# A change to a kernel

A Trainium2 kernel in raw Bass. Each change is traced through the code before it is run; then its result is given, and at the end why.

## The inputs

From the reference program:

~~~python
kernel_name = 'mk_adaln_d1_jaxref_r8_d32ec3'
_drawn_inputs = setup_inputs
def setup_inputs(seed: int=0):
    np.random.seed(seed)
    _w = jnp.asarray
    def _L0_attn_setup():
        import jax, jax.numpy as jnp
        import numpy as np
        DIM = 128
        NUM_HEADS = 16
        DIM_HEAD = 64
        INNER = NUM_HEADS * DIM_HEAD
        def rotate_half(t):
            x1, x2 = jnp.split(t, 2, axis=-1)
            return jnp.concatenate([-x2, x1], axis=-1)
        def rope_pos(n, d, dtype=jnp.float32):
            inv_freq = 1.0 / 10000.0 ** (jnp.arange(0, d, 2, dtype=jnp.float32) / d)
            freqs = jnp.arange(n, dtype=jnp.float32)[:, None] * inv_freq[None, :]
            return jnp.concatenate([freqs, freqs], axis=-1).astype(dtype)
        def apply_rope(pos, t):
            return t * jnp.cos(pos) + rotate_half(t) * jnp.sin(pos)
        key = jax.random.key(seed)
        k1, k2, k3, k4 = jax.random.split(key, 4)
        b, n = (2, 256)
        x = jax.random.normal(k1, (b, n, DIM), dtype=jnp.float32)
        s = DIM ** (-0.5)
        Wq = jax.random.normal(k2, (DIM, INNER), dtype=jnp.float32) * s
        Wkv = jax.random.normal(k3, (DIM, 2 * DIM_HEAD), dtype=jnp.float32) * s
        Wo = jax.random.normal(k4, (INNER, DIM), dtype=jnp.float32) * INNER ** (-0.5)
        return {'x': x, 'Wq': Wq, 'Wkv': Wkv, 'Wo': Wo}
    _L0_attn_in = _L0_attn_setup()
    def _L0_ffn_setup():
        import jax, jax.numpy as jnp
        import numpy as np
        TOP_K = 2
        N_EXPERTS = 8
        key = jax.random.key(seed)
        k1, k2, k3, k4 = jax.random.split(key, 4)
        B, C, L, O, E = (8, 512, 128, 128, N_EXPERTS)
        scale = 1.0 / np.sqrt(L)
        return {'x': jax.random.normal(k1, (B, C, L), dtype=jnp.float32), 'gate_w': jax.random.normal(k2, (E, L), dtype=jnp.float32) * scale, 'expert_w': jax.random.normal(k3, (E, O, L), dtype=jnp.float32) * scale, 'expert_b': jax.random.normal(k4, (E, O), dtype=jnp.float32) * scale}
    _L0_ffn_in = _L0_ffn_setup()
    _L0_c = _w((lambda *s: np.random.randn(*s).astype(np.float32) * 0.05)(2, 128))
    _L0_wmod = _w((lambda *s: np.random.randn(*s).astype(np.float32) * 0.05)(128, 6 * 128) * 128 ** (-0.5))
    _d = {'L0_attn_x': _L0_attn_in['x'], 'L0_attn_Wq': _L0_attn_in['Wq'], 'L0_attn_Wkv': _L0_attn_in['Wkv'], 'L0_attn_Wo': _L0_attn_in['Wo'], 'L0_ffn_gate_w': _L0_ffn_in['gate_w'], 'L0_ffn_expert_w': _L0_ffn_in['expert_w'], 'L0_ffn_expert_b': _L0_ffn_in['expert_b'], 'L0_c': _L0_c, 'L0_wmod': _L0_wmod}
    _x0 = _d['L0_attn_x']
    _d['L0_attn_x'] = jax.random.normal(jax.random.fold_in(jax.random.key(seed), 1), (2, 1024, 128), dtype=_x0.dtype)
    del _x0
    return _d
def setup_inputs(seed=0):
    import zlib
    import numpy as np
    out = dict(_drawn_inputs(seed))
    spreads = {}
    factors = {'L0_ffn_expert_b': 6.066}
    for name, (base, spread) in spreads.items():
        noise = np.random.default_rng([zlib.crc32(name.encode()), seed]).standard_normal(out[name].shape)
        drawn = base * np.exp(spread * noise) if base else spread * noise
        out[name] = jnp.asarray(drawn.astype(out[name].dtype))
    for name, factor in factors.items():
        out[name] = (out[name] * factor).astype(out[name].dtype)
    return out
~~~

## The kernel

This version passes the check below. Parts that the changes do not touch are left out, as marked.

~~~python
import numpy as np
import concourse.bass as bass
from concourse import mybir
from contextlib import ExitStack
B, N, DIM = 2, 1024, 128
HEADS, DH = 16, 64
HALF = DH // 2
EXPERTS, TOPK = 8, 2
T = 128
TILES = N // T
PAIRS = HEADS // 2
STEPS = PAIRS * B
TOTAL = TILES * STEPS
BANK = 512
SCALE = float(DH) ** -0.5
EPS = 1e-5
MASKED = 3.0e38
SA, CA, GA, SB, CB, GB = range(6)
LOOPS = ((2, 8), (10, 14))
def blocks(j):
    return j + 1
def uses(j):
    return 1 if blocks(j) <= 4 else 2
def first_part(j):
    return blocks(j) if uses(j) == 1 else min(blocks(j) - 2, 4)
ACT_ALONE = 1
ROWS_BY_VECTOR = 2
def stages(j, step):
    table = {
        0: [("kv", j + 1)],
        1: [("wo", j - 1), ("comb_T", j - 2)],
        9: [("norm2_T", j - 1), ("k_T", j + 1)],
        14: [("norm1_T", j + 2), ("router", j - 1)],
        15: [("bias", j - 2)],
    }
    if j == 0:
        table[0] = [("kv", 1), ("q_second", 0)]
    return [(name, t) for name, t in table.get(step, []) if 0 <= t < TILES]
HEAD = [("norm1_T", 0), ("kv", 0), ("q_first", 0), ("k_T", 0), ("norm1_T", 1)]
TAIL = [("comb_T", TILES - 2), ("bias", TILES - 2), ("norm2_T", TILES - 1), ("router", TILES - 1),
        ("comb_T", TILES - 1), ("bias", TILES - 1)]
FILLS = {"norm1_T": (0, 1), "kv": (0, 1), "q_first": (1, 1), "q_second": (1, 1), "k_T": (1, 0),
         "wo": (1, 0), "norm2_T": (0, 1), "router": (1, 0), "comb_T": (0, 1),
         "bias": (1, 0)}
def ledger():
    a, b = 1, 0
    at_step, at_stage = {}, {}
    def stage(name, t):
        nonlocal a, b
        at_stage[name, t] = (a, b)
        a, b = a + FILLS[name][0], b + FILLS[name][1]
    for name, t in HEAD:
        stage(name, t)
# ... lines 54 to 62 left out
AT_STEP, AT_STAGE = ledger()
RSTD = {(1, 0): 1, (1, 1): 2}
# ... lines 65 to 70 left out
def added(t, n):
    return n + (t * (STEPS + B) + B)
def summed_before(t, expert, b):
    return ((t - (TILES - 2)) * EXPERTS + expert) * B + b
def bank_counts(j, step):
    if isinstance(step, tuple):
        step, first = step
        a, b = AT_STEP[j, first]
        return (step - first) * uses(j) + a, (step - first) * uses(j) + b
    return AT_STEP[j, step]
def plan(j):
    steps, at = [], 0
    for first, end in LOOPS:
        steps += list(range(at, first)) + [(first, end)]
        at = end
    return steps + list(range(at, STEPS))
def score_chunks(j):
    width = blocks(j) * T
    if width % BANK == T and width > BANK:
        return T, [(0, BANK - T), (BANK - T, width)]
    return 0, [(c, min(c + BANK, width)) for c in range(0, width, BANK)]
def build(nc, x, wq, wkv, wo, gate, expert_w, expert_b, c_t, wmod,
          cos_q, sin_q, cos_k, sin_k, ident, mask, out):
    f32, f32r, bf16, u32 = mybir.dt.float32, mybir.dt.float32r, mybir.dt.bfloat16, mybir.dt.uint32
    ALU, ACT, AX = mybir.AluOpType, mybir.ActivationFunctionType, mybir.AxisListType
    ctx = ExitStack()
    with ctx:
        def sb(name, shape, dt=f32):
            return ctx.enter_context(nc.sbuf_tensor(name, shape, dt))
        def bank(name, shape):
            return ctx.enter_context(nc.psum_tensor(name, shape, f32))
        def sem(name):
            return ctx.enter_context(nc.semaphore(name))
        x_sb = sb("x_sb", [T, B, TILES, DIM])
        wq_sb = sb("wq_sb", [DIM, HEADS * DH])
        wkv_sb = sb("wkv_sb", [DIM, 2 * DH])
# ... lines 107 to 109 left out
        eb_sb = sb("eb_sb", [EXPERTS, DIM])
        wmod_sb = sb("wmod_sb", [DIM, 6 * DIM])
        c_sb = sb("c_sb", [DIM, B])
        cosq_sb, sinq_sb, cosk_sb, sink_sb = (sb(n, [T, TILES, DH]) for n in ("cosq", "sinq", "cosk", "sink"))
        ident_sb = sb("ident_sb", [T, T])
# ... lines 115 to 152 left out
        P = [sb(f"P{i}", [T, N]) for i in range(2)]
        PT = [[sb(f"PT{i}{h}", [T, N]) for h in range(2)] for i in range(2)]
# ... lines 155 to 162 left out
        neg_top = sb("neg_top", [T, B])
        e_sorted = sb("e_sorted", [T, B, 8])
        e_sum = sb("e_sum", [T, B])
        e_rec = sb("e_rec", [T, B])
        top_idx = sb("top_idx", [T, B, 8], u32)
        top_idx_f = sb("top_idx_f", [T, B, 8])
        top_w = sb("top_w", [T, B, TOPK])
        comb_k = sb("comb_k", [T, B, TOPK, EXPERTS])
        comb = [sb(f"comb{i}", [T, B, EXPERTS]) for i in range(2)]
        combT = sb("combT", [EXPERTS, B, T])
        y = [sb(f"y{b}", [T, DIM]) for b in range(B)]
        y_last = [sb(f"y_last{b}", [T, DIM]) for b in range(B)]
        y_gated = [sb(f"y_gated{b}", [T, DIM]) for b in range(B)]
        out_sb = [sb(f"out_sb{b}", [T, DIM]) for b in range(B)]
        S = [bank(f"S{h}", [T, N]) for h in range(2)]
        bankA = bank("bankA", [T, BANK])
        bankB = bank("bankB", [T, BANK])
        o_ps = bank("o_ps", [T, BANK])
        q_ps = bank("q_ps", [T, BANK])
        o_out, o_query, o_expert = (o_ps[:, i * T:(i + 1) * T] for i in range(3))
        def last_bank(t, half, b):
            if t == TILES - 1:
                return S[b][:, half * BANK:(half + 1) * BANK]
            return (S[half][:, BANK:2 * BANK], (o_ps, q_ps)[half][:])[b]
        def halves_swapped(columns):
            (pitch, parts), (_, n) = columns.ap
            return bass.AP(tensor=columns.tensor, offset=columns.offset + HALF,
                           ap=[[pitch, parts], [DH, n // DH], [-HALF, 2], [1, HALF]])
        loaded = {n: sem(f"loaded_{n}") for n in ("x0", "x1", "mod", "tables0", "tables", "consts", "mask", "w", "late")}
        gates_full = sem("gates_full")
        gates_read = sem("gates_read")
        masks_ready = sem("masks_ready")
        halves_ready = sem("halves_ready")
        consts_ready = sem("consts_ready")
        silu_exp = sem("silu_exp")
        silu_ready = sem("silu_ready")
        stats_ready = sem("stats_ready")
        rstd_ready = sem("rstd_ready")
        normed1_ready = sem("normed1_ready")
        normed2_ready = sem("normed2_ready")
        fullA, fullB = sem("fullA"), sem("fullB")
        freeA, freeB = sem("freeA"), sem("freeB")
# ... lines 205 to 216 left out
        least_ready = [sem("least_even"), sem("least_odd")]
        probs = [sem("probs_even"), sem("probs_odd")]
        o_full = sem("o_full")
        o_free = sem("o_free")
        recips_ready = sem("recips_ready")
        rows_ready = sem("rows_ready")
        cols_ready = sem("cols_ready")
        wo_last = sem("wo_last")
        attn_last = sem("attn_last")
        x1_last = sem("x1_last")
        products = sem("products")
        summed = sem("summed")
        finishing = sem("finishing")
        out_last = sem("out_last")
        x1_ready = sem("x1_ready")
        sorted_ready = sem("sorted_ready")
        router_exp = sem("router_exp")
        comb_ready = sem("comb_ready")
        y_added = sem("y_added")
        y_ready = sem("y_ready")
        out_ready = sem("out_ready")
        stored = sem("stored")
        dve_link, pool_link = sem("dve_link"), sem("pool_link")
        block = ctx.enter_context(nc.Block())
        @block.sync
        def _(sp):
            x_v = x.rearrange("b (j p) d -> p b j d", p=T)
            for b in range(B):
                sp.dma_start(x_sb[:, b, 0:2, :], x_v[:, b, 0:2, :]).then_inc(loaded["x0"], 16)
            sp.dma_start(ident_sb[:], ident).then_inc(loaded["consts"], 16)
            sp.dma_start(wkv_sb[:], wkv).then_inc(loaded["w"], 16)
            tables = [(dst, src.rearrange("(j p) d -> p j d", p=T)) for dst, src in
                      ((cosk_sb, cos_k), (sink_sb, sin_k), (cosq_sb, cos_q), (sinq_sb, sin_q))]
            for dst, src in tables:
                sp.dma_start(dst[:, 0:1, :], src[:, 0:1, :]).then_inc(loaded["tables0"], 16)
            sp.dma_start(wq_sb[:], wq).then_inc(loaded["w"], 16)
            sp.dma_start(mask_sb[:], mask).then_inc(loaded["mask"], 16)
            for dst, src in tables:
                sp.dma_start(dst[:, 1:TILES, :], src[:, 1:TILES, :]).then_inc(loaded["tables"], 16)
            for b in range(B):
                sp.dma_start(x_sb[:, b, 2:TILES, :], x_v[:, b, 2:TILES, :]).then_inc(loaded["x1"], 16)
            sp.dma_start(wo_sb[:], wo.rearrange("(h p) d -> p h d", p=2 * DH)).then_inc(loaded["late"], 16)
            sp.dma_start(we_sb[:], expert_w).then_inc(loaded["late"], 16)
            sp.dma_start(gate_sb[:], gate).then_inc(loaded["late"], 16)
            sp.dma_start(eb_sb[:], expert_b).then_inc(loaded["late"], 16)
            def feed(j, hp, b, s):
                if not (isinstance(s, int) and s < 2):
                    sp.wait_ge(q_turned, s - 1)
                sp.dma_start(q_feed[b][:].bitcast(f32).rearrange("p h d -> p (h d)"),
                             q_split[:, j % 2, b].bitcast(f32).rearrange("p n h s d -> p (n h s d)")
                             [:, bass.ds(hp * 4 * DH, 4 * DH)]).then_inc(q_fed[b], 16)
            def store(t):
                for b in range(B):
                    if t == TILES - 1:
                        sp.wait_ge(out_last, b + 1)
                    else:
                        sp.wait_ge(out_ready, B * t + b + 1)
                    sp.dma_start(out[b, t * T:(t + 1) * T, :], (y_last if t == TILES - 1 else out_sb)[b][:]).then_inc(stored, 16)
            for j in range(TILES):
                if j >= 1:
                    sp.wait_ge(q_ready, (j - 1) * STEPS + 2)
                for b in range(B):
                    if j == 0:
                        sp.wait_ge(wide_ready, b + 1)
                    feed(j, 0, b, j * STEPS + b)
                if j >= 1:
                    sp.wait_ge(q_ready, (j - 1) * STEPS + PAIRS)
                with sp.Fori(1, PAIRS // 2) as hp:
                    for b in range(B):
                        feed(j, hp, b, hp * 2 + (j * STEPS + b))
                if j == 0:
                    sp.wait_ge(wide_ready, 4)
                else:
                    sp.wait_ge(q_ready, j * STEPS)
                with sp.Fori(PAIRS // 2, PAIRS) as hp:
                    for b in range(B):
                        feed(j, hp, b, hp * 2 + (j * STEPS + b))
                if j >= 3:
                    store(j - 3)
            for t in range(TILES - 3, TILES):
                store(t)
            sp.wait_ge(stored, 16 * B * TILES)
        @block.tensor
        def _(pe):
            def fill(free, count):
                if not (isinstance(count, int) and count < 1):
                    pe.wait_ge(free, count)
# ... lines 304 to 349 left out
            def product_read(j, step):
                if isinstance(step, int) and step == 0:
                    if j >= 3:
                        pe.wait_ge(y_added, added(j - 3, STEPS))
                elif j >= 2:
                    pe.wait_ge(y_added, step + added(j - 2, 0))
# ... lines 356 to 370 left out
            def pv(j, step, b):
                a_count, b_count = bank_counts(j, step)
                pe.wait_ge(freeA, a_count + uses(j))
                pe.wait_ge(freeB, b_count + uses(j))
                nb = blocks(j)
                for k in range(nb):
                    for h in range(2):
                        last = nc.tensor.matmul(o_out[h * DH:(h + 1) * DH, :], v_sb[:, b, k, :],
                                                PT[b][h][:, k * T:(k + 1) * T],
                                                start=(k == 0), stop=(k == nb - 1))
                last.then_inc(o_full, 1)
            def stage(name, t):
# ... lines 383 to 425 left out
                elif name == "router":
                    nb_ = AT_STAGE["norm2_T", t][1]
                    pe.wait_ge(freeB, nb_ + 1)
                    fill(freeA, a)
                    for i in range(B):
                        last = nc.tensor.matmul(bankA[:, i * EXPERTS:(i + 1) * EXPERTS], h2T[:, t % 2, i, :], gate_sb[:],
                                                start=True, stop=True)
                    last.then_inc(fullA, 1)
                elif name == "comb_T":
                    pe.wait_ge(comb_ready, t + 1)
                    fill(freeB, b)
                    for i in range(B):
                        last = nc.tensor.transpose(bankB[0:EXPERTS, i * T:(i + 1) * T], comb[t % 2][:, i, :], ident_sb[:])
                    last.then_inc(fullB, 1)
                elif name == "bias":
                    pe.wait_ge(freeB, AT_STAGE["comb_T", t][1] + 1)
                    fill(freeA, a)
                    for i in range(B):
                        last = nc.tensor.matmul(bankA[:, i * DIM:(i + 1) * DIM], combT[:, i, :], eb_sb[:],
                                                start=True, stop=True)
                    last.then_inc(fullA, 1)
            def last_products(t, half, b):
                if t == TILES - 2 and half == 1 and b == 1:
                    pe.wait_ge(cols_ready, TOTAL)
                if t == TILES - 1 and half == 1:
                    pe.wait_ge(summed, summed_before(t - 1, 4 * b + 3, 0) + 1)
                nc.tensor.matmul(last_bank(t, half, b), h2T[:, t % 2, b, :], we_sb[:, half * BANK:(half + 1) * BANK],
                                 start=True, stop=True).then_inc(products, 1)
            def last_projection(b, first, end):
                pe.wait_ge(o_free, TOTAL - 2)
                for hp in range(first, end):
                    last = nc.tensor.matmul(S[b][:, 0:DIM], oT[(TILES - 1) % 2][:, b, hp, :], wo_sb[:, hp, :],
                                            start=(hp == 0), stop=(hp == PAIRS - 1))
                if end == PAIRS:
                    last.then_inc(wo_last, 1)
            def one_step(j, step, at, hp, b, prev, nxt):
                s = step + j * STEPS
                queries(s + 2, b)
                for h in range(2):
                    if nxt is not None:
                        qk(nxt, s + 1, 1 - b, h)
                    turn_probs(j, s, at, h)
                    if h == 0 and isinstance(s, int) and s == TOTAL - 1:
                        last_projection(0, 0, PAIRS - 1)
                side_work(j, s, step, hp, b, prev is None)
                if prev is not None:
                    pv(prev[0], prev[1], 1 - b)
            pe.wait_ge(silu_ready, 1)
            for n, m in enumerate((SA, CA, SB, CB)):
                last = nc.tensor.matmul(bankA[:, n * B:(n + 1) * B], wmod_sb[:, m * DIM:(m + 1) * DIM],
                                        silu[:, 2, :], start=True, stop=True)
            last.then_inc(fullA, 1)
            pe.wait_ge(loaded["consts"], 16)
            pe.wait_ge(loaded["w"], 32)
            for name, t in HEAD[:-1]:
                stage(name, t)
                if name == "q_first":
                    for n, m in enumerate((GA, GB)):
                        for i in range(B):
                            last = nc.tensor.matmul(S[1][:, (n * B + i) * DIM:(n * B + i + 1) * DIM],
                                                    silu_rows[:, i, :], wmod_sb[:, m * DIM:(m + 1) * DIM],
                                                    start=True, stop=True)
                    last.then_inc(gates_full, 1)
            queries(0, 0)
            queries(1, 1)
            ka, kb = AT_STAGE["k_T", 0]
            pe.wait_ge(freeA, ka + 1)
            pe.wait_ge(masks_ready, 1)
# ... lines 494 to 497 left out
            for j in range(TILES):
                for step in plan(j):
# ... lines 500 to 507 left out
                    if step == STEPS - 1 and nxt is not None:
                        pe.wait_ge(freeA, AT_STAGE["k_T", nxt][0] + 1)
                    one_step(j, step, step, step // 2, step % 2, prev, nxt)
                    if step == 0 and j == 1:
                        pe.wait_ge(loaded["late"], 64)
                    for name, t in stages(j, step):
                        stage(name, t)
# ... lines 515 to 525 left out
            for b in range(B):
                last_products(TILES - 2, 0, b)
            last_products(TILES - 2, 1, 0)
            stage(*TAIL[2])
            last_products(TILES - 2, 1, 1)
            stage(*TAIL[3])
            pe.wait_ge(attn_last, B)
            for b in range(B):
                last_products(TILES - 1, 0, b)
            last_products(TILES - 1, 1, 0)
            stage(*TAIL[4])
            last_products(TILES - 1, 1, 1)
            stage(*TAIL[5])
        @block.scalar
        def _(act):
            act.dma_start(c_sb[:], c_t).then_inc(loaded["mod"], 16)
            act.dma_start(wmod_sb[:], wmod).then_inc(loaded["mod"], 16)
            def turn_queries(s, b):
                exact = isinstance(s, int)
                act.wait_ge(q_turned, s + 1)
                if not (exact and s < 3):
                    nc.scalar.copy(recip_cols[1 - b][:], q_ps[:, 2 * T:3 * T]).then_inc(cols_ready, 1)
                if not (exact and s >= TOTAL):
                    nc.scalar.copy(qT[b][:].rearrange("p h t -> p (h t)"), q_ps[:, 0:2 * T]).then_inc(qT_ready, 1)
            def keep_probs(j, s, at, b, h):
                a, bc = bank_counts(j, at)
                if uses(j) == 1 and h == 1:
                    if j < ACT_ALONE:
                        act.wait_ge(fullB, bc + 1)
                        if not (isinstance(s, int) and s < 2):
                            act.wait_ge(o_full, s)
                        nc.scalar.copy(PT[b][h][:, 0:blocks(j) * T], bankB[:, 0:blocks(j) * T]).then_inc(freeB, 1)
                    return
                cols = first_part(j) * T
                act.wait_ge(fullA, a + (h + 1))
                if not (isinstance(s, int) and s < 2):
                    act.wait_ge(o_full, s)
                nc.scalar.copy(PT[b][h][:, 0:cols], bankA[:, 0:cols]).then_inc(freeA, 1)
            def exponential(j, s, b, h, turned):
                act.wait_ge(least_ready[h], s + 1)
                if turned is not None:
                    act.wait_ge(*turned)
                width, at = blocks(j) * T, score_chunks(j)[0]
                nc.scalar.activation(P[h][:, 0:width], S[h][:, at:at + width], ACT.Exp,
                                     bias=least[:, h:h + 1], scale=-1.0,
                                     accum_out=sums[b][:, h:h + 1]).then_inc(probs[h], 1)
            def one_step(j, step, at, b, nxt):
# ... lines 573 to 575 left out
                for h in range(2):
                    keep_probs(j, s, at, b, h)
                    if nxt is not None:
# ... lines 579 to 582 left out
                        if not (isinstance(s, int) and s < 1):
                            act.wait_ge(recips_ready, s)
                        exponential(nxt, s + 1, 1 - b, h, turned)
            def stage(name, t):
                a, b = AT_STAGE[name, t]
                if name == "norm1_T":
                    act.wait_ge(fullB, b + 1)
                    if t == 0:
                        act.wait_ge(freeA, 1)
                    for i in range(B):
                        last = nc.scalar.activation(h1T[:, t % 2, i, :], bankB[:, i * T:(i + 1) * T], ACT.Identity,
                                                    bias=mod_cols[:, 0, i:i + 1], scale=mod_cols[:, 1, i:i + 1])
                    last.then_inc(freeB, 1)
                elif name == "norm2_T":
                    act.wait_ge(fullB, b + 1)
                    for i in range(B):
                        last = nc.scalar.activation(h2T[:, t % 2, i, :], bankB[:, i * T:(i + 1) * T], ACT.Identity,
                                                    bias=mod_cols[:, 2, i:i + 1], scale=mod_cols[:, 3, i:i + 1])
                    last.then_inc(freeB, 1)
                elif name == "q_first":
                    wide_highs(0)
                elif name == "router":
                    act.wait_ge(sorted_ready, t + 1)
                    for i in range(B):
                        last = nc.scalar.activation(e_sorted[:, i, :], sorted_l[:, i, :], ACT.Exp,
                                                    bias=neg_top[:, i:i + 1], accum_out=e_sum[:, i:i + 1])
                    last.then_inc(router_exp, 1)
                elif name == "k_T":
                    act.wait_ge(fullA, a + 1)
                    nc.scalar.copy(k_stack[:, :, :, t * T:(t + 1) * T],
                                   bankA[:].rearrange("p (s b t) -> p s b t", s=2, b=B)).then_inc(freeA, 1)
            def wide_highs(c):
                for i in range(B):
                    act.wait_ge(wide_sum, 2 * c + i + 1)
                    nc.scalar.copy(q_split[:, 0, i, 4 * c:4 * c + 4, :, 0, :].rearrange("p n h d -> p (n h) d"),
                                   wide_cos[:, i]).then_inc(wide_high, 1)
            act.wait_ge(halves_ready, 1)
            nc.scalar.activation(warm[:], minus_half[:], ACT.Exp)
            act.wait_ge(loaded["mod"], 32)
            nc.scalar.activation(silu[:, 0, :], c_sb[:], ACT.Exp, scale=-1.0).then_inc(silu_exp, 1)
            act.wait_ge(loaded["consts"], 16)
            nc.scalar.copy(ident_bf[:], ident_sb[:])
            nc.scalar.copy(ident_r[:], ident_sb[:])
            for name, t in HEAD[:-1]:
                stage(name, t)
                if name == "kv":
                    act.wait_ge(loaded["mask"], 16)
                    nc.scalar.copy(mask_bf[:], mask_sb[:]).then_inc(masks_ready, 1)
            turn_queries(0, 0)
            turn_queries(1, 1)
            for h in range(2):
# ... lines 634 to 639 left out
                            for b in range(B):
                                one_step(j, hp * 2 + b, (hp * 2 + b, step[0]), b, j)
                        continue
                    nxt = j if step < STEPS - 1 else (j + 1 if j + 1 < TILES else None)
                    one_step(j, step, step, step % 2, nxt)
                    for name, t in stages(j, step):
                        stage(name, t)
                    if step == 1 and j == 0:
                        wide_highs(1)
            turn_queries(TOTAL + 2, 0)
            for name, t in TAIL:
                stage(name, t)
        @block.vector
        def _(dve):
            links = [0]
            def link(ins):
                links[0] += 1
                ins.then_inc(dve_link, 1)
                dve.wait_ge(dve_link, links[0])
            def smallest(j, s, h):
                dve.wait_ge(scores[h], s + 1)
                width, at = blocks(j) * T, score_chunks(j)[0]
                nc.vector.tensor_reduce(least[:, h:h + 1], S[h][:, at:at + width], AX.X, ALU.min)\
                    .then_inc(least_ready[h], 1)
            def keep_probs(j, s, at, b, h):
                _, bc = bank_counts(j, at)
                if (uses(j) == 1 and h == 0) or j < ACT_ALONE:
                    return
                first = 0 if uses(j) == 1 else first_part(j)
                cols = (blocks(j) - first) * T
                dve.wait_ge(fullB, bc + 1 if uses(j) == 1 else bc + (h + 1))
                if not (isinstance(s, int) and s < 2):
                    dve.wait_ge(o_full, s)
                nc.vector.tensor_copy(PT[b][h][:, first * T:first * T + cols], bankB[:, 0:cols]).then_inc(freeB, 1)
            def reciprocals(j, s, b):
                dve.wait_ge(probs[1], s + 1)
                if not (isinstance(s, int) and s < 2):
                    dve.wait_ge(rows_ready, s - 1)
                nc.vector.reciprocal(recips[b][:], sums[b][:]).then_inc(recips_ready, 1)
                if j < ROWS_BY_VECTOR:
                    dve.wait_ge(recips_ready, s + 1)
                    nc.vector.tensor_copy(recip_rows[b][:], recips[b][:].unsqueeze(2).to_broadcast([T, 2, DH]))\
                        .then_inc(rows_ready, 1)
            def expert(j, step, hp, b):
                dve.wait_ge(y_added, step + (added(j - 2, 0) - 1))
                nc.vector.scalar_tensor_tensor(out=y[b][:], in0=o_expert, scalar=comb[j % 2][:, b, bass.ds(hp, 1)],
                                               in1=y[b][:], op0=ALU.mult, op1=ALU.add).then_inc(y_added, 1)
            def later(j):
                return uses(j) == 2
            def one_step(j, step, at, hp, b, nxt, prev, prev_hp, before):
                s = step + j * STEPS
                for h in range(2):
                    if nxt is not None:
                        smallest(nxt, s + 1, h)
                    keep_probs(j, s, at, b, h)
                    if h == 0 and before is not None:
                        expert(*before)
                    if h == 0:
                        reciprocals(j, s, b)
                outputs(j, step, s, hp, b, prev, prev_hp)
# ... lines 700 to 713 left out
            def norm_stats(tiles, stats_, mean_var_):
                for i in range(B):
                    last = nc.vector.bn_stats(stats_[:, i, :], tiles[:, i, :])
                link(last)
                for i in range(B):
                    last = nc.vector.bn_aggr(mean_var_[:, i, :], stats_[:, i, :])
                last.then_inc(stats_ready, 1)
            def normalise(tiles, dst, mean_var_, rstd_, ready):
                for i in range(B):
                    last = nc.vector.tensor_scalar(dst[:, i, :], tiles[:, i, :], mean_var_[:, i, 0:1],
                                                   rstd_[:, i:i + 1], ALU.subtract, ALU.mult)
                last.then_inc(ready, 1)
            def norm1_stats(t):
                if t < TILES:
                    norm_stats(x_sb[:, :, t, :], stats, mean_var)
            def norm1(t):
                if t < TILES:
                    dve.wait_ge(rstd_ready, RSTD[1, t])
                    if t >= 1:
                        dve.wait_ge(fullB, AT_STAGE["norm1_T", t - 1][1] + 1)
                    normalise(x_sb[:, :, t, :], normed1, mean_var, rstd, normed1_ready)
            def norm2_stats(t):
                dve.wait_ge(x1_ready, t + 1)
                norm_stats(x_sb[:, :, t, :], stats2, mean_var2)
            def norm2(t):
                dve.wait_ge(rstd_ready, RSTD[2, t])
                normalise(x_sb[:, :, t, :], normed2, mean_var2, rstd2, normed2_ready)
            def rope(columns, dst_cos, dst_sin, cos, sin, heads):
                nc.vector.tensor_tensor(dst_cos, columns.rearrange("p (h d) -> p h d", d=DH),
                                        cos.unsqueeze(1).to_broadcast([T, heads, DH]), ALU.mult)
                return nc.vector.tensor_tensor(
                    dst_sin.rearrange("p h (x d) -> p h x d", x=2), halves_swapped(columns),
                    sin.rearrange("p (x d) -> p x d", x=2).unsqueeze(1).to_broadcast([T, heads, 2, HALF]), ALU.mult)
            def wide_low(c, i):
                dve.wait_ge(wide_high, 2 * c + i + 1)
                heads = q_split[:, 0, i, 4 * c:4 * c + 4]
                nc.vector.tensor_tensor(heads[:, :, :, 1, :].rearrange("p n h d -> p (n h) d"), wide_cos[:, i],
                                        heads[:, :, :, 0, :].rearrange("p n h d -> p (n h) d").bitcast(f32),
                                        ALU.subtract).then_inc(wide_ready, 1)
            def stage(name, t):
                a, b = AT_STAGE[name, t]
                if name == "kv":
                    dve.wait_ge(fullB, b + 1)
                    kv = bankB[:, 0:B * 2 * DH].rearrange("p (b d) -> p b d", b=B)
                    nc.vector.tensor_copy(v_sb[:, :, t, :], kv[:, :, DH:2 * DH])
                    if t >= 1:
                        dve.wait_ge(k_ready, t)
                    for i in range(B):
                        last = rope(bankB[:, i * 2 * DH:i * 2 * DH + DH], k_cos[:, i:i + 1], k_sin[:, i:i + 1],
                                    cosk_sb[:, t, :], sink_sb[:, t, :], 1)
                    last.then_inc(freeB, 1)
                elif name in ("q_first", "q_second"):
                    c = int(name == "q_second")
                    for i, (bank_, full, free, count) in enumerate(((bankA, fullA, freeA, a), (bankB, fullB, freeB, b))):
                        dve.wait_ge(full, count + 1)
                        if c == 1:
                            dve.wait_ge(wide_ready, i + 1)
                        rope(bank_[:], wide_cos[:, i], wide_sin[:, i], cosq_sb[:, 0, :], sinq_sb[:, 0, :], 8)\
                            .then_inc(free, 1)
                    if c == 0:
                        for i in range(B):
                            wide_low(0, i)
                elif name == "wo":
                    dve.wait_ge(fullA, a + 1)
                    nc.vector.tensor_tensor(attn[:], bankA[:, 0:B * DIM].rearrange("p (b d) -> p b d", b=B),
                                            gates[:, 0], ALU.mult).then_inc(freeA, 1)
                elif name == "router":
                    dve.wait_ge(fullA, a + 1)
                    nc.vector.tensor_copy(logits[:], bankA[:, 0:B * EXPERTS].rearrange("p (b e) -> p b e", b=B))\
                        .then_inc(freeA, 1)
                    dve.wait_ge(freeA, a + 1)
                    for i in range(B):
                        last = nc.vector.max(sorted_l[:, i, :], logits[:, i, :])
                    link(last)
                    nc.vector.tensor_scalar(neg_top[:], sorted_l[:, :, 0], -1.0, None, ALU.mult).then_inc(sorted_ready, 1)
                    for i in range(B):
                        last = nc.vector.max_index(top_idx[:, i, :], sorted_l[:, i, :], logits[:, i, :])
                    link(last)
                    link(nc.vector.tensor_copy(top_idx_f[:], top_idx[:]))
                elif name == "comb_T":
                    dve.wait_ge(fullB, b + 1)
                    nc.vector.tensor_copy(combT[:], bankB[0:EXPERTS, 0:B * T].rearrange("p (b t) -> p b t", b=B))\
                        .then_inc(freeB, 1)
                elif name == "bias":
                    dve.wait_ge(fullA, a + 1)
                    if t < TILES - 2:
                        dve.wait_ge(y_added, added(t, STEPS - (1 if later(t + 2) and t + 2 < TILES - 1 else 0)))
                        for i in range(B):
                            last = nc.vector.tensor_tensor(y[i][:], y[i][:], bankA[:, i * DIM:(i + 1) * DIM], ALU.add)
                    else:
                        for i in range(B):
                            last = nc.vector.tensor_copy(y[i][:], bankA[:, i * DIM:(i + 1) * DIM])
                    last.then_inc(freeA, 1)
                    dve.wait_ge(freeA, a + 1)
            def sum_products(t, first, end):
                for e in range(first, end):
                    for i in range(B):
                        n = summed_before(t, e, i)
                        if e % 4 == 0:
                            dve.wait_ge(products, (t - (TILES - 2)) * 4 + e // 4 * B + i + 1)
                        to = (y if t == TILES - 2 else y_last)[i]
                        column = last_bank(t, e // 4, i)[:, e % 4 * DIM:(e % 4 + 1) * DIM]
                        weight = comb[t % 2][:, i, e:e + 1]
                        if t == TILES - 1 and e == 0:
                            ins = nc.vector.tensor_scalar(to[:], column, weight, None, ALU.mult)
                        else:
                            if n >= B:
                                dve.wait_ge(summed, n - 1)
                            ins = nc.vector.scalar_tensor_tensor(out=to[:], in0=column, scalar=weight, in1=to[:],
                                                                 op0=ALU.mult, op1=ALU.add)
                        ins.then_inc(summed, 1)
            def gate_y(t, i):
                if t >= 1:
                    dve.wait_ge(out_ready, B * (t - 1) + i + 1)
                nc.vector.tensor_tensor(y_gated[i][:], y[i][:], gates[:, 1, i, :], ALU.mult).then_inc(y_ready, 1)
            def top_weights(t):
                dve.wait_ge(router_exp, t + 1)
                link(nc.vector.reciprocal(e_rec[:], e_sum[:]))
                link(nc.vector.tensor_tensor(top_w[:], e_sorted[:, :, 0:TOPK],
                                             e_rec[:].unsqueeze(2).to_broadcast([T, B, TOPK]), ALU.mult))
                for i in range(B):
                    for k in range(TOPK):
                        last = nc.vector.tensor_scalar(comb_k[:, i, k, :], iota_sb[:], top_idx_f[:, i, k:k + 1],
                                                       top_w[:, i, k:k + 1], ALU.is_equal, ALU.mult)
                link(last)
            def combine_weights(t):
                if t >= 2:
                    dve.wait_ge(y_ready, B * (t - 1))
                    dve.wait_ge(fullB, AT_STAGE["comb_T", t - 2][1] + 1)
                nc.vector.tensor_tensor(comb[t % 2][:], comb_k[:, :, 0, :], comb_k[:, :, 1, :], ALU.add).then_inc(comb_ready, 1)
                dve.wait_ge(comb_ready, t + 1)
# ... lines 845 to 867 left out
            def s_last(j, step):
                return j * STEPS + step == TOTAL - 1
            def gate_rows(part):
                g = gate_tmp[:, 2, :]
                if part == 0:
                    link(nc.vector.tensor_scalar(gate_tmp[:, 0, :], g, -1.0, None, ALU.mult))
                    link(nc.vector.tensor_tensor(gate_tmp[:, 1, :], g, gate_tmp[:, 0, :], ALU.max))
                elif part == 1:
                    link(nc.vector.tensor_scalar(gate_tmp[:, 1, :], gate_tmp[:, 1, :], 0.25, None, ALU.max))
                    link(nc.vector.tensor_scalar(gate_tmp[:, 0, :], g, 0.0, 2.0, ALU.is_ge, ALU.mult))
                else:
                    link(nc.vector.tensor_scalar(gate_tmp[:, 0, :], gate_tmp[:, 0, :], -1.0, None, ALU.add))
                    link(nc.vector.tensor_tensor(gates[:].rearrange("p g b d -> p (g b d)"), gate_tmp[:, 0, :],
                                                 gate_tmp[:, 1, :], ALU.mult))
            for j in range(TILES):
                for step in plan(j):
# ... lines 884 to 916 left out
                    if step == 0 and j == 0:
                        dve.wait_ge(loaded["x1"], 16 * B)
                        dve.wait_ge(consts_ready, 1)
                    if step == 8 and j >= 1:
# ... lines 921 to 938 left out
            def last_attention(i):
                tile_ = x_sb[:, i, TILES - 1, :]
                dve.wait_ge(wo_last, i + 1)
                nc.vector.tensor_tensor(attn[:, i, :], S[i][:, 0:DIM], gates[:, 0, i, :], ALU.mult)\
                    .then_inc(attn_last, 1)
                dve.wait_ge(attn_last, i + 1)
                nc.vector.tensor_tensor(tile_, tile_, attn[:, i, :], ALU.add).then_inc(x1_last, 1)
                dve.wait_ge(x1_last, i + 1)
                link(nc.vector.bn_stats(stats2[:, i, :], tile_))
                ins = nc.vector.bn_aggr(mean_var2[:, i, :], stats2[:, i, :])
                if i == B - 1:
                    ins.then_inc(stats_ready, 1)
# ... lines 951 to 953 left out
            combine_weights(TILES - 2)
            outputs(TILES - 1, STEPS, TOTAL, None, 0, TILES - 1, PAIRS - 1)
            stage(*TAIL[0])
            last_attention(1)
            stage(*TAIL[1])
            norm2(TILES - 1)
            sum_products(TILES - 2, 0, 4)
            stage(*TAIL[3])
            sum_products(TILES - 2, 4, 6)
            top_weights(TILES - 1)
            combine_weights(TILES - 1)
            sum_products(TILES - 2, 6, EXPERTS)
            dve.wait_ge(summed, summed_before(TILES - 1, 0, 0))
            for i in range(B):
                gate_y(TILES - 2, i)
            sum_products(TILES - 1, 0, 4)
            stage(*TAIL[4])
            sum_products(TILES - 1, 4, EXPERTS)
            dve.wait_ge(summed, summed_before(TILES, 0, 0))
            dve.wait_ge(fullA, AT_STAGE["bias", TILES - 1][0] + 1)
            for i in range(B):
                nc.vector.tensor_tensor(y_last[i][:], y_last[i][:], bankA[:, i * DIM:(i + 1) * DIM], ALU.add)\
                    .then_inc(finishing, 1)
            for i in range(B):
                dve.wait_ge(finishing, i + 1)
                nc.vector.tensor_tensor(y_last[i][:], y_last[i][:], gates[:, 1, i, :], ALU.mult).then_inc(finishing, 1)
            for i in range(B):
                dve.wait_ge(finishing, B + i + 1)
                nc.vector.tensor_tensor(y_last[i][:], y_last[i][:], x_sb[:, i, TILES - 1, :], ALU.add)\
                    .then_inc(out_last, 1)
        @block.gpsimd
        def _(pool):
            links = [0]
            def link(ins):
                links[0] += 1
                ins.then_inc(pool_link, 1)
                pool.wait_ge(pool_link, links[0])
            def inverse_deviation(count, mean_var_, var_eps_, rstd_):
                pool.wait_ge(stats_ready, count)
                link(nc.gpsimd.tensor_scalar(var_eps_[:], mean_var_[:, :, 1], EPS, None, ALU.add))
                nc.gpsimd.tensor_tensor(rstd_[:], var_eps_[:], minus_half[:], ALU.pow).then_inc(rstd_ready, 1)
            def keys(t):
                pool.wait_ge(freeB, AT_STAGE["kv", t][1] + 1)
                if t >= 1:
                    pool.wait_ge(fullA, AT_STAGE["k_T", t - 1][0] + 1)
                link(nc.gpsimd.tensor_tensor(k_cos[:], k_cos[:], k_sin[:], ALU.add))
                nc.gpsimd.tensor_copy(k_split[:, :, 2, :], k_cos[:])
                link(nc.gpsimd.tensor_copy(k_split[:, :, 0, :], k_cos[:]))
                nc.gpsimd.tensor_tensor(k_split[:, :, 1, :], k_cos[:], k_split[:, :, 0, :].bitcast(f32),
                                        ALU.subtract).then_inc(k_ready, 1)
            def wide_queries(c):
                for i in range(B):
                    a, b = AT_STAGE[("q_first", "q_second")[c], 0]
                    pool.wait_ge((freeA, freeB)[i], (a, b)[i] + 1)
                    nc.gpsimd.tensor_tensor(wide_cos[:, i], wide_cos[:, i], wide_sin[:, i], ALU.add).then_inc(wide_sum, 1)
            def query_pair(j, step, hp, b):
                n = step + (j * STEPS + 1)
                pool.wait_ge(rope_parts, n)
                nc.gpsimd.tensor_tensor(rope_cos[:, b], rope_cos[:, b], rope_sin[:, b], ALU.add).then_inc(rope_sum, 1)
                pair = q_split[:, (j + 1) % 2, b, bass.ds(hp, 1)]
                pool.wait_ge(rope_sum, n)
                nc.gpsimd.tensor_copy(pair[:, :, :, 0, :], rope_cos[:, b].unsqueeze(1)).then_inc(rope_high, 1)
                pool.wait_ge(rope_high, n)
                nc.gpsimd.tensor_tensor(pair[:, :, :, 1, :], rope_cos[:, b].unsqueeze(1),
                                        pair[:, :, :, 0, :].bitcast(f32), ALU.subtract).then_inc(q_ready, 1)
            def rows(s, b):
                pool.wait_ge(recips_ready, s + 1)
                if not (isinstance(s, int) and s < 2):
                    pool.wait_ge(o_full, s)
                nc.gpsimd.tensor_tensor(recip_rows[b][:], recips[b][:].unsqueeze(2).to_broadcast([T, 2, DH]),
                                        ones[:], ALU.mult).then_inc(rows_ready, 1)
            def residual(t):
                pool.wait_ge(freeA, AT_STAGE["wo", t][0] + 1)
                nc.gpsimd.tensor_tensor(x_sb[:, :, t, :], x_sb[:, :, t, :], attn[:], ALU.add).then_inc(x1_ready, 1)
            def result(t, i):
                pool.wait_ge(y_ready, B * t + i + 1)
                if t >= 1:
                    pool.wait_ge(stored, 16 * B * t)
                nc.gpsimd.tensor_tensor(out_sb[i][:], y_gated[i][:], x_sb[:, i, t, :], ALU.add).then_inc(out_ready, 1)
# ... lines 1033 to 1075 left out
def rope_tables():
    inv_freq = (1.0 / np.power(np.float32(10000.0), np.arange(0, DH, 2, dtype=np.float32) / np.float32(DH))).astype(np.float32)
    freqs = np.arange(N, dtype=np.float32)[:, None] * inv_freq[None, :]
    cos = np.cos(np.concatenate([freqs, freqs], axis=1)).astype(np.float32)
    sin = np.sin(np.concatenate([-freqs, freqs], axis=1)).astype(np.float32)
    s = np.float32(-SCALE)
    return cos * s, sin * s, cos, sin
def kernel(L0_attn_x, L0_attn_Wq, L0_attn_Wkv, L0_attn_Wo, L0_ffn_gate_w, L0_ffn_expert_w, L0_ffn_expert_b,
# ... lines 1084 to 1099 left out
    aps = [nc.dram_tensor(f"{k}_dram", v.shape, mybir.dt.from_np(v.dtype), kind="ExternalInput").ap()
           for k, v in arrays.items()]
    out = nc.dram_tensor("out_dram", (B, N, DIM), mybir.dt.float32, kind="ExternalOutput").ap()
# ... lines 1103 to 1106 left out
~~~

## The check

Each version is built for the chip and then run in the instruction-level simulator with its race detector on. The run must end, and the outputs must be finite and agree with the reference within bounds. A version can fail by a data race, a semaphore race, a deadlock, NaN or inf, wrong values, a read of memory that it has not written, or a refusal by the build. The simulator fills memory that was never written with NaN and refuses most reads of bytes that still belong to an earlier tile.

## Change 1, to the kernel above

~~~diff
--- before.py
+++ after.py
@@ -38,7 +38,7 @@
     return [(name, t) for name, t in table.get(step, []) if 0 <= t < TILES]
 HEAD = [("norm1_T", 0), ("kv", 0), ("q_first", 0), ("k_T", 0), ("norm1_T", 1)]
 TAIL = [("comb_T", TILES - 2), ("bias", TILES - 2), ("norm2_T", TILES - 1), ("router", TILES - 1),
-        ("comb_T", TILES - 1), ("bias", TILES - 1)]
+        ("comb_T", TILES - 1)]
 FILLS = {"norm1_T": (0, 1), "kv": (0, 1), "q_first": (1, 1), "q_second": (1, 1), "k_T": (1, 0),
          "wo": (1, 0), "norm2_T": (0, 1), "router": (1, 0), "comb_T": (0, 1),
          "bias": (1, 0)}
@@ -172,6 +172,7 @@
         combT = sb("combT", [EXPERTS, B, T])
         y = [sb(f"y{b}", [T, DIM]) for b in range(B)]
         y_last = [sb(f"y_last{b}", [T, DIM]) for b in range(B)]
+        scaled = sb("scaled", [T, B, 4, DIM])
         y_gated = [sb(f"y_gated{b}", [T, DIM]) for b in range(B)]
         out_sb = [sb(f"out_sb{b}", [T, DIM]) for b in range(B)]
         S = [bank(f"S{h}", [T, N]) for h in range(2)]
@@ -188,7 +189,7 @@
             (pitch, parts), (_, n) = columns.ap
             return bass.AP(tensor=columns.tensor, offset=columns.offset + HALF,
                            ap=[[pitch, parts], [DH, n // DH], [-HALF, 2], [1, HALF]])
-        loaded = {n: sem(f"loaded_{n}") for n in ("x0", "x1", "mod", "tables0", "tables", "consts", "mask", "w", "late")}
+        loaded = {n: sem(f"loaded_{n}") for n in ("x0", "x1", "c", "mod", "tables0", "tables", "consts", "mask", "wkv", "wq", "late")}
         gates_full = sem("gates_full")
         gates_read = sem("gates_read")
         masks_ready = sem("masks_ready")
@@ -226,6 +227,8 @@
         x1_last = sem("x1_last")
         products = sem("products")
         summed = sem("summed")
+        scaled_ready = sem("scaled_ready")
+        rest_summed = sem("rest_summed")
         finishing = sem("finishing")
         out_last = sem("out_last")
         x1_ready = sem("x1_ready")
@@ -243,13 +246,14 @@
             x_v = x.rearrange("b (j p) d -> p b j d", p=T)
             for b in range(B):
                 sp.dma_start(x_sb[:, b, 0:2, :], x_v[:, b, 0:2, :]).then_inc(loaded["x0"], 16)
+            sp.dma_start(wmod_sb[:], wmod).then_inc(loaded["mod"], 16)
             sp.dma_start(ident_sb[:], ident).then_inc(loaded["consts"], 16)
-            sp.dma_start(wkv_sb[:], wkv).then_inc(loaded["w"], 16)
+            sp.dma_start(wkv_sb[:], wkv).then_inc(loaded["wkv"], 16)
             tables = [(dst, src.rearrange("(j p) d -> p j d", p=T)) for dst, src in
                       ((cosk_sb, cos_k), (sink_sb, sin_k), (cosq_sb, cos_q), (sinq_sb, sin_q))]
             for dst, src in tables:
                 sp.dma_start(dst[:, 0:1, :], src[:, 0:1, :]).then_inc(loaded["tables0"], 16)
-            sp.dma_start(wq_sb[:], wq).then_inc(loaded["w"], 16)
+            sp.dma_start(wq_sb[:], wq).then_inc(loaded["wq"], 16)
             sp.dma_start(mask_sb[:], mask).then_inc(loaded["mask"], 16)
             for dst, src in tables:
                 sp.dma_start(dst[:, 1:TILES, :], src[:, 1:TILES, :]).then_inc(loaded["tables"], 16)
@@ -471,13 +475,15 @@
                 if prev is not None:
                     pv(prev[0], prev[1], 1 - b)
             pe.wait_ge(silu_ready, 1)
+            pe.wait_ge(loaded["mod"], 16)
             for n, m in enumerate((SA, CA, SB, CB)):
                 last = nc.tensor.matmul(bankA[:, n * B:(n + 1) * B], wmod_sb[:, m * DIM:(m + 1) * DIM],
                                         silu[:, 2, :], start=True, stop=True)
             last.then_inc(fullA, 1)
             pe.wait_ge(loaded["consts"], 16)
-            pe.wait_ge(loaded["w"], 32)
             for name, t in HEAD[:-1]:
+                if name in ("kv", "q_first"):
+                    pe.wait_ge(loaded["wkv" if name == "kv" else "wq"], 16)
                 stage(name, t)
                 if name == "q_first":
                     for n, m in enumerate((GA, GB)):
@@ -535,11 +541,18 @@
             last_products(TILES - 1, 1, 0)
             stage(*TAIL[4])
             last_products(TILES - 1, 1, 1)
-            stage(*TAIL[5])
+            pe.wait_ge(summed, summed_before(TILES - 2, 3, 1) + 1)
+            pe.wait_ge(freeB, AT_STAGE["comb_T", TILES - 1][1] + 1)
+            for b in range(B):
+                nc.tensor.matmul(o_ps[:, b * DIM:(b + 1) * DIM], combT[:, b, :], eb_sb[:], start=True, stop=False)
+                for e in range(4):
+                    pe.wait_ge(scaled_ready, b * 4 + e + 1)
+                    last = nc.tensor.matmul(o_ps[:, b * DIM:(b + 1) * DIM], ident_sb[:], scaled[:, b, e, :],
+                                            start=False, stop=(e == 3))
+                last.then_inc(rest_summed, 1)
         @block.scalar
         def _(act):
-            act.dma_start(c_sb[:], c_t).then_inc(loaded["mod"], 16)
-            act.dma_start(wmod_sb[:], wmod).then_inc(loaded["mod"], 16)
+            act.dma_start(c_sb[:], c_t).then_inc(loaded["c"], 16)
             def turn_queries(s, b):
                 exact = isinstance(s, int)
                 act.wait_ge(q_turned, s + 1)
@@ -618,7 +631,7 @@
                                    wide_cos[:, i]).then_inc(wide_high, 1)
             act.wait_ge(halves_ready, 1)
             nc.scalar.activation(warm[:], minus_half[:], ACT.Exp)
-            act.wait_ge(loaded["mod"], 32)
+            act.wait_ge(loaded["c"], 16)
             nc.scalar.activation(silu[:, 0, :], c_sb[:], ACT.Exp, scale=-1.0).then_inc(silu_exp, 1)
             act.wait_ge(loaded["consts"], 16)
             nc.scalar.copy(ident_bf[:], ident_sb[:])
@@ -649,6 +662,13 @@
             turn_queries(TOTAL + 2, 0)
             for name, t in TAIL:
                 stage(name, t)
+            act.wait_ge(comb_ready, TILES)
+            for b in range(B):
+                act.wait_ge(products, 4 + B + b + 1)
+                for e in range(4):
+                    nc.scalar.activation(scaled[:, b, e, :], last_bank(TILES - 1, 1, b)[:, e * DIM:(e + 1) * DIM],
+                                         ACT.Copy, scale=comb[(TILES - 1) % 2][:, b, 4 + e:5 + e])\
+                        .then_inc(scaled_ready, 1)
         @block.vector
         def _(dve):
             links = [0]
@@ -963,16 +983,15 @@
             top_weights(TILES - 1)
             combine_weights(TILES - 1)
             sum_products(TILES - 2, 6, EXPERTS)
+            stage(*TAIL[4])
             dve.wait_ge(summed, summed_before(TILES - 1, 0, 0))
             for i in range(B):
                 gate_y(TILES - 2, i)
             sum_products(TILES - 1, 0, 4)
-            stage(*TAIL[4])
-            sum_products(TILES - 1, 4, EXPERTS)
-            dve.wait_ge(summed, summed_before(TILES, 0, 0))
-            dve.wait_ge(fullA, AT_STAGE["bias", TILES - 1][0] + 1)
+            dve.wait_ge(summed, summed_before(TILES - 1, 4, 0))
             for i in range(B):
-                nc.vector.tensor_tensor(y_last[i][:], y_last[i][:], bankA[:, i * DIM:(i + 1) * DIM], ALU.add)\
+                dve.wait_ge(rest_summed, i + 1)
+                nc.vector.tensor_tensor(y_last[i][:], y_last[i][:], o_ps[:, i * DIM:(i + 1) * DIM], ALU.add)\
                     .then_inc(finishing, 1)
             for i in range(B):
                 dve.wait_ge(finishing, i + 1)
~~~

### Trace

1. The diff in order:
- `TAIL` loses `("bias", 7)`.
- A new SBUF tensor `scaled` is `[T, B, 4, DIM]`, 2*4*128*4 = 4096 bytes per partition.
- `loaded` gains `c`, `wkv` and `wq`, and loses `w`.
- `scaled_ready` and `rest_summed` are new semaphores.
- The `wmod` load moves from the scalar queue to the sync queue.
- PE waits `mod` 16, then `wkv` and `wq` per head stage.
- At the tail, PE accumulates bias plus four scaled products per batch in `o_ps`.
- ACT waits `c` 16, and at the end writes `scaled` from `S[b][:, 512:1024]`.
- DVE takes `comb_T` 7 earlier, drops experts 4 to 7 of tile 7, and adds `o_ps`.

2. Does anything still index the removed bias stage? PE's `stage(*TAIL[5])` and DVE's `AT_STAGE["bias", TILES - 1]` wait both go. ACT iterates over `TAIL` and has no bias branch. `comb_T` 7 precedes the removed entry, so its counts should not shift, though `ledger` is partly left out. Printed uses close.

3. Who waits for the moved loads? `c_sb` is read by ACT after `act.wait_ge(loaded["c"], 16)`. `wmod_sb` is read by PE after `pe.wait_ge(loaded["mod"], 16)`, and the gate matmuls follow on the same engine. Each semaphore has one DMA, so 16 means all of its bytes landed, as the Trainium skill's DMA page states. Head order is `norm1_T`, `kv`, `q_first`, `k_T`: `wkv` is waited before `kv`, `wq` before `q_first`, and later query matmuls come after that on PE. The first transpose needs only `consts`. No printed line still names `loaded["w"]`. Closed for the printed lines.

4. Does moving `comb_T` earlier on DVE make a cycle? DVE waits there for PE's transpose. PE reaches it after `last_products(7,0,0)`, `(7,0,1)` and `(7,1,0)`. The last of these waits `summed` at `summed_before(6,3,0)+1` = 7. The transpose waits `comb_ready` 8. DVE has by then run all sixteen sums of tile 6 and `combine_weights(7)`. Then `last_products(7,1,1)` waits `summed` 15, also already issued. The preceding bias 6 matmul has read `combT` before the transpose on PE's in-order matmul stream, so the overwrite is safe. No cycle.

5. ACT's scaled products: `products` is 4 after tile 6, then 5 and 6 for tile 7 half 0, 7 for half 1 batch 0, and 8 for half 1 batch 1. ACT waits 4+2+0+1 = 7 and 4+2+1+1 = 8, which match. It reads `S[0]` bank 1, then `S[1]` bank 1.
Tile 6's reads of those banks end at `summed` 7 and 15, which PE waited for. DVE's sums for tile 7 experts 0 to 3 read the other banks, `S[b][:, 0:512]`. The weight is `comb[1][:, b, 4+e:5+e]`; `comb_ready` 8 covers its write, and no later write exists. A `[T,1]` fp32 scale in SBUF is a legal ACT operand, and the output is SBUF. Closed.

6. PE's first write of `o_ps`: it held `last_bank(6, 0, 1)`, read by DVE in experts 0 to 3 with i = 1. The last read has n = 7 and brings `summed` to 8. PE waits `summed_before(6,3,1)+1` = 8. That write after read is ordered. `freeB` at `comb_T`+1 covers `combT`. `ident_sb` came under `consts`.
For b = 0, waits on `scaled_ready` are 1, 2, 3, 4; for b = 1 they are 5, 6, 7, 8, all incremented by ACT alone in that order. Shapes are 8x128 by 8x128 for the bias and 128x128 by 128x128 for the products, fp32 throughout.

7. Does opening the second group hurt the first? Batch 0 starts with `start=True` at columns 0:128 and is fully accumulated before batch 1's `start=True` at 128:256. By the PSUM page of the Trainium skill, that start clears written-bits over the bank but not data. Batch 0 adds nothing more, so its sum survives. Values are right: bias plus experts 4 to 7 in `o_ps`, experts 0 to 3 in `y_last`.

8. DVE's counts: `summed_before(7,4,0)` is (8+4)*2 = 24, and the last sum of expert 3, i = 1, has n = 23, giving 24. `finishing` then goes 1, 2 for the adds and 3, 4 for the gates, as before. No hang there.

9. Is the read of `o_ps` ordered with all PE writes to that bank? `last.then_inc(rest_summed, 1)` fires at the end of batch 0. DVE's first trip executes `dve.wait_ge(rest_summed, 0 + 1)` and reads `o_ps[:, 0:128]`. PE goes straight on to batch 1: `nc.tensor.matmul(o_ps[:, b * DIM:(b + 1) * DIM], combT..., start=True` at columns 128:256 of the same 2 KiB bank, all four quadrants. That bias matmul has no wait; the four after it wait only on ACT's `scaled_ready` 5 to 8. None depends on `finishing` or on any DVE read.
Columns are disjoint, but the Trainium skill's PSUM page says a PE write and a VectorE read in one bank and quadrant collide even at disjoint columns.

10. Could another chain order them? DVE reaches the read after `summed` 24, with eight sums of tile 7 and two `gate_y` in front. ACT's batch 1 products need only `products` 8, which needs only `summed` 15. So batch 1 may well finish first in time, but no semaphore says so: `rest_summed` 1 does not imply the batch 1 matmuls have finished. The removed code had one `fullA` increment after both batches' bias matmuls, and DVE waited for it before either read; that whole-bank guard is gone. The pair stays unordered. The second trip, with `rest_summed` 2, is ordered.

11. Weighing: loads, counts, accumulation values and the moved `comb_T` hold in the printed lines. The first fault met is DVE's batch 0 add reading the `o_ps` bank while PE's batch 1 matmuls may write it. It is an absence of order rather than a certain overlap, since timing may separate them; a detector that works by order should report it. The forecast is a PSUM bank conflict, with a pass left possible if only overlapping bytes or actual time count.

Verdict before the run: it fails with a data race (chance of passing: 33 in 100).

### Result

The version failed with a data race.

~~~text
PsumBankConflict: PSUM bank conflict (core 0): DVE READ(o_ps) and the earlier PE WRITE(o_ps) both use PSUM bank 6, partitions 0-31, and nothing orders them: the earlier instruction is PE instruction #4204 and engine DVE is only synchronized with PE instructions through #4199.
Prior Instruction I-5720 :  PE Matmult wait:S[scaled_ready]>=8 out=[dt.float32@o_ps_set+128:[[512, 128], [1, 128]]] in=[dt.float32@scaled_set+896:[[1024, 128], [1, 128]], dt.float32@ident_sb_set:[[128, 128], [1, 128]]] start_tensor_calc=False stop_tensor_calc=True tile_size=(128, 128) tile_position=(0, 0)  update:S[rest_summed]++1
Current Instruction I-10655 : DVE TensorTensor wait:S[rest_summed]>=1 out=[dt.float32@y_last0_set:[[128, 128], [1, 128]]] in=[dt.float32@y_last0_set:[[128, 128], [1, 128]], dt.float32@o_ps_set:[[512, 128], [1, 128]]] op=AluOpType.add  update:S[finishing]++1
~~~

## Trying a fix

Step 9 found it: DVE's `o_ps` read, waiting `rest_summed` 1, is synchronized through PE #4199, while batch 1's last matmul, #4204, writes bank 6. Both reads must follow both batches' matmuls, so the wait needs count `B`; a second bank would need its own guard.

~~~diff
--- before.py
+++ after.py
@@ -991,5 +991,5 @@
             dve.wait_ge(summed, summed_before(TILES - 1, 4, 0))
             for i in range(B):
-                dve.wait_ge(rest_summed, i + 1)
+                dve.wait_ge(rest_summed, B)
                 nc.vector.tensor_tensor(y_last[i][:], y_last[i][:], o_ps[:, i * DIM:(i + 1) * DIM], ALU.add)\
                     .then_inc(finishing, 1)
~~~

Count 2 comes only from the last batch 1 matmul, so both DVE reads follow every PE write to the bank. PE's batch 1 depends on `scaled_ready`, hence on `products` 8 and `summed` 15, never on these reads, so no deadlock arises. The race detector had reached the final adds, and `finishing` keeps its counts. What remains is a wrong value or a late fault that this one hid; both look unlikely. Chance of passing: 93 in 100.

The patched version passed the check.

The pass confirms that a wait for both batches orders each `o_ps` read after every PE write to that bank; the patched version was not run on a chip. It cures the fault, and with one bank it adds no needless order. It gives up DVE's batch 0 add beside PE's batch 1 matmuls. The plan's "must" was too strong, since the batch 0 read may also come before batch 1's matmuls if PE waits for it: a wait for `finishing` 1 before batch 1's first matmul would give that order, untested here.

## Why change 1 failed

The deciding rule comes from the PSUM page that step 9 names and from the message: two engines may not use one bank and quadrant unordered, disjoint columns included. Before the change, a single `fullA` increment, issued after both batches' bias matmuls, came before either read.

A chip is exposed too: the page reports error 1004 and wrong read data when such accesses overlap. Whether they overlap here in time was not run.

The trace in hindsight. The forecast was right, and by the true cause. Step 9 decided it, and step 10 showed no other chain orders the pair. The word "only" in step 10 is too strong: ACT's products also wait for `comb_ready` 8, and PE passes waits for `attn_last` and `comb_ready` 8 before the matmul that brings `products` to 8. DVE gives all of these before its `o_ps` reads, so none orders the pair. Step 2 relied in part on the partly left-out `ledger`, which it said. The result settles step 11's doubt whether the checker needs overlapping bytes: it reported columns 128:256 against 0:128. The patched version's pass bears out the counts and values of steps 5 to 8 as far as the check tests them.

To carry over. When an accumulation is split into parts that are released one by one to another engine, check that any later part which the producer writes to the PSUM bank and quadrants of the part being read, even at other columns, is ordered before or after that read.
